# A change to a kernel

A Trainium2 kernel in raw Bass. Each change is traced through the code before it is run; then its result is given, and at the end why.

## The inputs

From the reference program:

~~~python
kernel_name = 'mk_flamingo_gated_d1_seqx_r4_eba8a0'
~~~

The reference program's inputs, by name, type and shape:

~~~text
x: float32 [2, 1024, 256]
ctx_1024: float32 [2, 77, 256]
g_xattn: float32 [1]
g_ffn: float32 [1]
L0_xattn_Wq: float32 [256, 256]
L0_xattn_bq: float32 [256]
L0_xattn_Wk: float32 [256, 256]
L0_xattn_bk: float32 [256]
L0_xattn_Wv: float32 [256, 256]
L0_xattn_bv: float32 [256]
L0_xattn_Wo: float32 [256, 256]
L0_xattn_bo: float32 [256]
L0_ffn_router_w: float32 [256, 8]
L0_ffn_w_in: float32 [8, 256, 256]
L0_ffn_b_in: float32 [8, 256]
L0_ffn_w_out: float32 [8, 256, 256]
L0_ffn_b_out: float32 [8, 256]
~~~

## The kernel

This version passes the check below. Parts that the changes do not touch are left out, as marked.

~~~python
from contextlib import ExitStack
import numpy as np
import concourse.bass as bass
from concourse import mybir
F32 = mybir.dt.float32
F32R = mybir.dt.float32r
F16 = mybir.dt.float16
I32 = mybir.dt.int32
U32 = mybir.dt.uint32
ALU = mybir.AluOpType
ACT = mybir.ActivationFunctionType
AX_X = mybir.AxisListType.X
P = 128
BATCH, SEQ, D = 2, 1024, 256
KV, NH, DH = 77, 16, 16
E, TOPK = 8, 2
TOK = BATCH * SEQ
TILES = TOK // P
BLK = 4
BLOCKS = TILES // BLK
BN = BLK * P
HH = NH // 2
HALF = HH * KV
CH = 5
CS = HALF // CH
CLEN = [CS] * (CH - 1) + [HALF - CS * (CH - 1)]
ROWS = [(0, 64), (0, 64), (0, P), (64, P), (64, P)]
UNITS = [(0, 3), (1, 4), (2,)]
ORDER = [k for unit in UNITS for k in unit]
CHEADS = [(CS * k // KV, (CS * k + CLEN[k] - 1) // KV + 1) for k in range(CH)]
MQ = 96
MH = 4
MCOLS = MQ + 2 * MH
VW = DH + 1
HT = TILES // BATCH
STAGES = [(0, 8), (8, 12), (12, 16)]
SIZE = [t1 - t0 for t0, t1 in STAGES]
GROUP = [0, 0, 1]
GT = [12, 4]
PAIRS = [GT[n] * P * TOPK for n in range(2)]
NT = [(PAIRS[n] - E) // P + E for n in range(2)]
JB = NT[0]
ALL = NT[0] + NT[1]
Q = TOPK * HT
SEGS = 3 * E
PACK = 8
WORDS = [-(-NT[n] // PACK) for n in range(2)]
LIST = WORDS[0] * PACK
XRING = 16
W = D + 1
XL = 8
HOLD = 13
YU = 5
YC_AT = JB + 9
COMBINE_AT = JB + 7
YRING = 16
EPS = 1e-5
AFTER = {
    "ranks_1": 0, "count_1": 0, "place_1": 1, "experts_1": 3, "split": 1, "project": 2, "residual": 3,
    "norm2": 5, "z2T": 6, "logits": 7, "take": 7, "exp": 7, "softmax_end": 8, "choose_0": 8, "choose_1": 9,
    "ranks": 10, "count": 10, "place": 11, "experts": 12,
}
def constants():
    p = np.arange(P)
    parts = {
        "ident": np.eye(P),
        "tri": (p[:, None] < p[None, :]),
        "mask_k": (p[:, None] // DH == np.arange(HH)[None, :]),
        "mask_v": np.stack([(CS * k + p)[:, None] // KV == np.arange(HH) for k in range(CH)], 1),
        "iota_t": np.broadcast_to(np.arange(LIST), (P, LIST)),
        "iota_e8": np.broadcast_to(np.arange(E) - E, (P, E)),
        "not_first_8": np.broadcast_to(np.arange(E * 8) % 8 != 0, (P, E * 8)),
        "not_first_4": np.broadcast_to(np.arange(E * 4) % 4 != 0, (P, E * 4)),
        "ones_s": np.ones((P, SEGS)),
        "step": np.broadcast_to(np.where(np.arange(SEGS) % E < E - 1, 1, 1 - E) * (np.arange(SEGS) < SEGS - 1),
                                (P, SEGS)),
        "bits": np.broadcast_to(float(E) ** (np.arange(LIST) % PACK), (P, LIST)),
        "out_row": p[:, None] + P * np.arange(TOPK * GT[0])[None, :],
        "ones_a": np.broadcast_to(((p == 0) | (p == 32))[:, None], (P, P)),
        "ones_b": np.broadcast_to(((p == 64) | (p == 96))[:, None], (P, P)),
        "sel": np.stack([(p[:, None] - MH * h == np.arange(HALF) // KV)
                         & (np.arange(HALF) // KV < MH)
                         | (p[:, None] - MQ - MH * h == np.arange(HALF) // KV - MH)
                         & (np.arange(HALF) // KV >= MH) for h in range(2)], 1),
    }
    place, cols, at = {}, [], 0
    for name, a in parts.items():
        a = np.asarray(a, np.float32).reshape(P, -1)
        place[name] = (at, at + a.shape[1])
        at += a.shape[1]
        cols.append(a)
    return np.ascontiguousarray(np.concatenate(cols, 1)), place
def empty_slots():
    t = np.zeros((NT[0] * P, W), np.float32)
    t[:, D] = PAIRS[0] + np.arange(NT[0] * P)
    return t
def build(nc, a, place):
    ctx = ExitStack()
    with ctx:
        early, late = ExitStack(), ExitStack()
        def sb(name, shape, dt, st=ctx):
            return st.enter_context(nc.sbuf_tensor(name, shape, dt))
        def sem(name):
            return ctx.enter_context(nc.semaphore(name))
        n_small = place["sel"][0]
        x_sb = sb("x_sb", [P, TILES, D], F32)
        cst = sb("cst", [P, n_small], F32)
        gates_in = sb("gates_in", [P, 2], F32)
        tg = sb("tg", [P, 2], F32)
        w_hi = [sb(f"w{n}_hi", [P, E * 2 * D], F32R) for n in ("in", "out")]
        w_lo = [sb(f"w{n}_lo", [P, E * 2 * D], F32R) for n in ("in", "out")]
        btab = sb("btab", [P, E * D], F32R)
        ones_a = sb("ones_a", [P, P], F32R)
        ones_b = sb("ones_b", [P, P], F32R)
        tri16 = sb("tri16", [P, 2, P], F16)
        lg = sb("lg", [P, TILES, E], F32)
        zT_hi = sb("zT_hi", [P, 2, BN], F32R)
        zT_lo = sb("zT_lo", [P, 2, BN], F32R)
        c_sb = sb("c_sb", [P, BLK, D], F32)
        wo_hi = sb("wo_hi", [P, 2, D], F32R)
        wo_lo = sb("wo_lo", [P, 2, D], F32R)
        obias = sb("obias", [P, D], F32R)
        stage = sb("stage", [P, 2, 2 * D], F32)
        bcol = sb("bcol", [P, 6], F32)
# ... lines 125 to 135 left out
        z2a = sb("z2a", [P, HT * W], F32)
        ptop = sb("ptop", [P, TOPK, TILES], F32)
        dst_i = sb("dst_i", [P, ALL], U32)
        pos_u = sb("pos_u", [P, len(STAGES), Q], U32)
        ex_i = sb("ex_i", [1, WORDS[0] + WORDS[1]], I32)
# ... lines 141 to 157 left out
        def setup_view(n):
            at[0] += n
            return prob[:, at[0] - n:at[0]]
# ... lines 161 to 167 left out
        def mo(name, shape, dt):
            return sb(name, shape, dt, late)
# ... lines 170 to 199 left out
        ex_f = mo("ex_f", [1, LIST], F32)
        xg = mo("xg", [P, XRING, W], F32)
        xT_hi = mo("xT_hi", [P, 2, D], F32R)
        xT_lo = mo("xT_lo", [P, 2, D], F32R)
# ... lines 204 to 209 left out
        def pair(name):
            return ctx.enter_context(nc.psum_tensor(name, [P, 2, 512], F32))
# ... lines 212 to 217 left out
        slots = [nc.dram_tensor(f"slots{n}", [NT[n] * P, W], F32, kind="Internal").ap() for n in range(2)]
        y_rows = [nc.dram_tensor(f"y_rows{n}", [PAIRS[0] + NT[n] * P, D], F32, kind="Internal").ap()
# ... lines 220 to 227 left out
        s_second = [sem(f"s_second{s}") for s in range(len(STAGES))]
        pos_ready, row_ready, dst_ready = sem("pos_ready"), sem("row_ready"), sem("dst_ready")
        s_xl = [sem(f"s_xl{r}") for r in range(XL)]
        s_ys = [sem(f"s_ys{r}") for r in range(YRING)]
# ... lines 232 to 236 left out
        k_ps, kt_ready, v_ps, v_raw, v_ready, warm_ready = sem("k_ps"), sem("kt_ready"), sem("v_ps"), sem("v_raw"), sem("v_ready"), sem("warm_ready")
        kh_ready, kl_ready, k1_ready, ones_ready = sem("kh_ready"), sem("kl_ready"), sem("k1_ready"), sem("ones_ready")
        bo_ps, ob_ready, cst_ready, m_zero = sem("bo_ps"), sem("ob_ready"), sem("cst_ready"), sem("m_zero")
        bst_zero, bst_used, btab_ready, stage_used = sem("bst_zero"), sem("bst_used"), sem("btab_ready"), sem("stage_used")
# ... lines 241 to 254 left out
        def c(name):
            lo, hi = place[name]
            return cst[:, lo:hi]
# ... lines 258 to 260 left out
        y_t = [y_rows[n][0:PAIRS[n], :].rearrange("(k b t p) d -> k b p t d", p=P, t=2, k=TOPK) for n in range(2)]
        z2 = [z[:].rearrange("p (t w) -> p t w", w=W) for z in (z2a, z2b)]
        brow = z2a[0:1, 5 * W:5 * W + D]
        def y_of(k, u):
            if u == YU:
                return z2a[:, k * 2 * D:(k + 1) * 2 * D].rearrange("p (t d) -> p t d", t=2)
            at = u if u < YU else u - YU - 1
            return yc[k][:, 2 * at:2 * at + 2, :]
        def z2_rows(b):
            return z2[b // 2][:, b % 2 * BLK:(b % 2 + 1) * BLK, 0:D]
        def xs(b):
            return x_sb[:, b * BLK:(b + 1) * BLK, :]
        def unit(blk, half):
            return (2 * blk + half) % 3
        block = ctx.enter_context(nc.Block())
        @block.sync
        def _(sp):
            def two(w):
                return w.rearrange("(k p) n -> p k n", p=P)
# ... lines 280 to 294 left out
            for g in range(2):
                sp.wait_ge(bst_zero, 1)
                if g:
                    sp.wait_ge(bst_used, 1)
                for row, name in ((0, "b_in"), (32, "b_in"), (64, "b_out"), (96, "b_out")):
                    sp.dma_start(z2a[row:row + 1, 0:BLK * D],
                                 a[name][:, g * BLK * D:(g + 1) * BLK * D]).then_inc(s_bst[g], 16)
            sp.wait_ge(wq_ready, 1)
# ... lines 303 to 312 left out
            def rows_sent(s):
                for h in range(2):
                    sp.wait_ge(s_first[s][h], 16 * (SIZE[s] // 2))
                sp.wait_ge(s_second[s], 16 * SIZE[s])
            def load_slots(j):
                n = int(j >= JB)
                l = j - n * JB
                if j == 0:
# ... lines 321 to 326 left out
                if j >= XL:
                    sp.wait_ge(xT_ps, j - XL + 1)
                if j >= XRING:
                    sp.wait_ge(dst_ready, j - XRING + 1)
                sp.dma_start(xg[:, j % XRING, :], slots[n][l * P:(l + 1) * P, :]).then_inc(s_xl[j % XL], 16)
            def load_outputs(n):
                for r in range(YRING):
                    sp.wait_ge(s_ys[r], 16 * len(range(r, (JB, ALL)[n], YRING)))
                for u in range(GT[n] // 2):
                    at = n * GT[0] // 2 + u
                    for k in range(TOPK):
                        sp.dma_start(y_of(k, at), y_t[n][k, u]).then_inc(s_yc[at], 16)
            def store(u):
                sp.wait_ge(out_ready, u + 1)
                sp.dma_start(out_t[u], x_sb[:, 2 * u:2 * u + 2, :]).then_inc(s_out, 16)
# ... lines 342 to 350 left out
            sp.wait_ge(s_out, 16 * TILES // 2)
        @block.gpsimd
        def _(pool):
            step = [0]
            def link(ins):
                step[0] += 1
                ins.then_inc(pool_step, 1)
                pool.wait_ge(pool_step, step[0])
            def inv_std(which, n, src, done):
                pool.wait_ge(src, n + 1)
                if which or n >= 3:
                    pool.wait_ge((z_ready, z2_ready)[which], n)
                link(nc.gpsimd.tensor_scalar(veps[:, which, :], mv[:, which, :, 1], EPS, None, ALU.add))
                link(nc.gpsimd.tensor_tensor(rstd[:, which, :], veps[:, which, :], half[:], ALU.pow))
                nc.gpsimd.tensor_tensor(nb[:, which, :], nm[:, which, :], rstd[:, which, :],
                                        ALU.mult).then_inc(done, 1)
            def split_weights(u0, u1):
                for u in range(u0, u1):
                    e, which = u // 2, u % 2
                    sl = slice(e * 2 * D, (e + 1) * 2 * D)
                    pool.wait_ge(s_stage[u % 2], 16 * (u // 2 + 1))
                    link(nc.gpsimd.tensor_copy(w_hi[which][:, sl], stage[:, u % 2, :]))
                    nc.gpsimd.tensor_tensor(w_lo[which][:, sl], stage[:, u % 2, :],
                                            w_hi[which][:, sl].bitcast(F32),
                                            ALU.subtract).then_inc(stage_used, 1)
            nc.gpsimd.memset(z2a[:, 0:BLK * D], 0.0).then_inc(bst_zero, 1)
            link(nc.gpsimd.memset(half[:], -0.5))
            nc.gpsimd.memset(obias[:].bitcast(F32), 0.0).then_inc(m_zero, 1)
            nc.gpsimd.memset(m_sb[:].bitcast(F32), 0.0).then_inc(m_zero, 1)
            nc.gpsimd.memset(mx[:], 0.0).then_inc(m_zero, 1)
            def key_blocks(b, part, dst, done):
                for h in range(2):
                    nc.gpsimd.tensor_tensor(
                        dst[b][:, h, :].rearrange("p (h n) -> p h n", n=KV),
                        part[:, h, b * KV:(b + 1) * KV].unsqueeze(1).broadcast_to([P, HH, KV]),
                        c("mask_k").unsqueeze(2).broadcast_to([P, HH, KV]), ALU.mult).then_inc(done, 1)
            link(nc.gpsimd.memset(vb[:], 0.0))
            inv_std(0, 0, var1, rstd1)
            pool.wait_ge(k_ps, 2)
            nc.gpsimd.memset(mx_first, 0.0).then_inc(m_zero, 1)
            pool.wait_ge(wq_h, 1)
            nc.gpsimd.tensor_tensor(wq_lo[:].rearrange("p k n -> p (k n)"), stage[:, 0, :],
                                    wq_hi[:].rearrange("p k n -> p (k n)").bitcast(F32),
                                    ALU.subtract).then_inc(wq_ready, 1)
            pool.wait_ge(s_cst, 16)
            pool.wait_ge(kt_ready, 1)
            key_blocks(0, kT_lo, kb_lo, kl_ready)
            mask_v = c("mask_v").rearrange("p (k h) -> p k h", h=HH)
            vb5 = vb[:].rearrange("p b a k (h w) -> p b a k h w", w=VW)
            for n in range(BATCH * CH):
                b, k = n // CH, n % CH
                pool.wait_ge(v_raw, n + 1)
                h0, h1 = CHEADS[k]
                nh = h1 - h0
                nc.gpsimd.tensor_tensor(
                    vb5[0:CLEN[k], b, :, k, h0:h1, 0:DH],
                    c_sb[0:CLEN[k], n % BLK, 0:2 * nh * DH].rearrange("p (a h w) -> p a h w", a=2, w=DH),
                    mask_v[0:CLEN[k], k, h0:h1].unsqueeze(1).unsqueeze(3).broadcast_to([CLEN[k], 2, nh, DH]),
                    ALU.mult).then_inc(v_ready, 1)
                if n == 3:
                    inv_std(0, 1, var1, rstd1)
            for b in range(BATCH):
                for h in range(2):
                    last = nc.gpsimd.tensor_copy(vb5[:, b, h, :, :, DH], mask_v)
            last.then_inc(v_ready, 1)
            key_blocks(1, kT_hi, kb_hi, k1_ready)
            key_blocks(1, kT_lo, kb_lo, k1_ready)
            for g in range(2):
                pool.wait_ge(s_bst[g], 64)
                sl = slice(g * BLK * D, (g + 1) * BLK * D)
                src = z2a[:, 0:BLK * D]
                link(nc.gpsimd.tensor_copy(btab[:, sl], src))
                for row in (32, 96):
                    last = nc.gpsimd.tensor_tensor(btab[row:row + 1, sl], src[row:row + 1, :],
                                                   btab[row:row + 1, sl].bitcast(F32), ALU.subtract)
                    if row == 32:
                        link(last)
                last.then_inc(bst_used, 1)
                pool.wait_ge(bst_used, g + 1)
            split_weights(0, 2)
            inv_std(0, 2, var1, rstd1)
            split_weights(2, 12)
            inv_std(0, 3, var1, rstd1)
            split_weights(12, 14)
            inv_std(1, 0, var2, rstd2)
            split_weights(14, 2 * E)
            inv_std(1, 1, var2, rstd2)
            def number_rows(s, k, h):
                t0, n = STAGES[s][0] % HT, SIZE[s] // 2
                pool.wait_ge(z2_ready, s + 2)
                if k:
                    pool.wait_ge(s_first[s][h], 16 * n)
                row = k * GT[GROUP[s]] + (0, 8, 0)[s] + h * n
                nc.gpsimd.tensor_copy(z2[int(s > 0)][:, t0 + h * n:t0 + (h + 1) * n, D:W],
                                      c("out_row")[:, row:row + n].unsqueeze(2)).then_inc(row_ready, 1)
            def send(s, k, t):
                q, h = k * SIZE[s] + t, 2 * t // SIZE[s]
                if q == 0:
                    pool.wait_ge(pos_ready, s + 1)
                    pool.wait_ge(s_fill[GROUP[s]], 16)
                if t % (SIZE[s] // 2) == 0:
                    pool.wait_ge(row_ready, 4 * s + 2 * k + h + 1)
                pool.indirect_dma_start(
                    out=slots[GROUP[s]], out_offset=bass.IndirectOffsetOnAxis(ap=pos_u[:, s, q:q + 1], axis=0),
                    in_=z2[int(s > 0)][:, STAGES[s][0] % HT + t, :], in_offset=None,
                ).then_inc(s_second[s] if k else s_first[s][h], 16)
            def scatter(j):
                pool.wait_ge(y_ready, j + 1)
                pool.wait_ge(dst_ready, j + 1)
                pool.indirect_dma_start(
                    out=y_rows[int(j >= JB)], out_offset=bass.IndirectOffsetOnAxis(ap=dst_i[:, j:j + 1], axis=0),
                    in_=y_sb[:, j % YRING, :], in_offset=None,
                ).then_inc(s_ys[j % YRING], 16)
            def send_stage(s):
                n = SIZE[s] // 2
                number_rows(s, 0, 0)
                number_rows(s, 0, 1)
                for t in range(SIZE[s]):
                    send(s, 0, t)
                for h in range(2):
                    number_rows(s, 1, h)
                    for t in range(h * n, (h + 1) * n):
                        send(s, 1, t)
                        if s == 0 and t == 2:
                            inv_std(1, 2, var2, rstd2)
            send_stage(0)
            send_stage(1)
            inv_std(1, 3, var2, rstd2)
            for j in range(HOLD):
                scatter(j)
            send_stage(2)
            for j in range(HOLD, ALL):
                scatter(j)
        @block.scalar
        def _(act):
            act.wait_ge(s_ctx, 16)
            for k in range(2):
                for b in range(BATCH):
                    last = nc.scalar.activation(
                        ctx_rep[:, k, b, :].rearrange("p (h n) -> p h n", h=HH),
                        ctxT[:, k, b * KV:(b + 1) * KV].unsqueeze(1).broadcast_to([P, HH, KV]), ACT.Copy)
            last.then_inc(rep_ready, 1)
            act.wait_ge(s_wq, 16)
            nc.scalar.activation(wq_hi[:].rearrange("p k n -> p (k n)"), stage[:, 0, :], ACT.Copy).then_inc(wq_h, 1)
            def split_z(b):
                act.wait_ge(zT_ps, 2 * b + 2)
                if b >= 3:
                    act.wait_ge(o_ps, 2)
                for k in range(2):
                    nc.scalar.activation(zT_hi[:, k, :], pG[:, k, :], ACT.Copy).then_inc(z_hi, 1)
            def split_q(b, h):
                act.wait_ge(q_ps, 2 * b + h + 1)
                if 2 * b + h >= 3:
                    act.wait_ge(s_ps, CH * (2 * b + h - 2))
                nc.scalar.activation(qT_hi[:, unit(b, h), :], pG[:, h, :], ACT.Identity,
                                     bias=bcol[:, h:h + 1]).then_inc(q_hi, 1)
            def negate_max(b, h):
                act.wait_ge(mT_ps, b + 2 if b else h + 1)
                first = b == 0 and h == 0
                src = pG if first else pM
                nc.scalar.activation(m_sb[0:MCOLS, int(first), :], src[0:MCOLS, 0, :], ACT.Copy,
                                     scale=-1.0).then_inc(m_ready, 1)
            def exp(b, s):
                h, k = s // CH, ORDER[s % CH]
                n = 2 * CH * b + s
                act.wait_ge(s_ps, n + 1)
                if b >= 1 and s % CH == 0:
                    act.wait_ge(pv_ps, BLK * (2 * (b - 1) + h + 1))
                at = (h * CH + k) * BN
                nc.scalar.activation(prob[0:CLEN[k], at:at + BN], pS[0:CLEN[k], n % 2, :],
                                     ACT.Exp).then_inc(exp_done, 1)
            def split_c(b):
                act.wait_ge(cT_ps, b + 1)
                act.wait_ge(q_ps, 6 if b < 2 else 2 * BLOCKS)
                nc.scalar.activation(zT_hi[:], pG[:], ACT.Copy).then_inc(c_hi, 1)
            def copy_z2(b):
                act.wait_ge(z2T_ps, b + 1)
                if b >= 1:
                    act.wait_ge(lg_ps, b)
                nc.scalar.activation(z2T[:], pL[b][:], ACT.Copy).then_inc(z2T_ready, 1)
            def scaled(which, src, dst, done):
                for i in range(BLK):
                    last = nc.scalar.activation(dst[:, i, :], src[:, i, :], ACT.Identity, bias=nb[:, which, i:i + 1],
                                                scale=rstd[:, which, i:i + 1])
                last.then_inc(done, 1)
            def norm1(b):
                act.wait_ge(rstd1, b + 1)
                act.wait_ge(zT_ps, 2 * b)
                scaled(0, xs(b), z_sb, z_ready)
            def norm2(b):
                act.wait_ge(rstd2, b + 1)
                if b == 0:
                    act.wait_ge(bst_used, 2)
                    act.wait_ge(ob_ready, 1)
                elif b == 2:
                    act.wait_ge(q_ps, 2 * BLOCKS)
                    act.wait_ge(zT_ps, 2 * BLOCKS)
                scaled(1, xs(b), z2_rows(b), z2_ready)
            def router_exp(n):
                act.wait_ge(dif_ready, n + 1)
                nc.scalar.activation(tmp[:, 0:SIZE[n], :], pr[:, 0:SIZE[n], :], ACT.Exp).then_inc(e_ready, 1)
            def take_v(n):
                k = n % CH
                act.wait_ge(v_ps, n + 1)
                if n >= BLK:
                    act.wait_ge(v_ready, n - BLK + 1)
                width = 2 * (CHEADS[k][1] - CHEADS[k][0]) * DH
                nc.scalar.activation(c_sb[0:CLEN[k], n % BLK, 0:width], pV[0:CLEN[k], n % 2, 0:width],
                                     ACT.Copy).then_inc(v_raw, 1)
            act.wait_ge(s_bias, 16)
            split_z(0)
            for n in range(3):
                take_v(n)
            split_q(0, 0)
            split_q(0, 1)
            act.wait_ge(s_sel, 16)
            nc.scalar.activation(sel[:].rearrange("p h n -> p (h n)"), sel_f, ACT.Copy).then_inc(cst_ready, 1)
            for n in range(3, 2 * CH):
                take_v(n)
            act.wait_ge(m_zero, 2)
            negate_max(0, 0)
            nc.scalar.activation(tri16[:, 0, :], c("tri"), ACT.Copy)
            nc.scalar.activation(ones_a[:], c("ones_a"), ACT.Copy)
            nc.scalar.activation(ones_b[:], c("ones_b"), ACT.Copy).then_inc(ones_ready, 1)
            act.wait_ge(s_wo, 16)
            nc.scalar.activation(wo_hi[:].rearrange("p k n -> p (k n)"), stage[:, 1, :], ACT.Copy).then_inc(wo_h, 1)
            act.wait_ge(s_brow, 32)
            nc.scalar.activation(tg[:], gates_in[:], ACT.Tanh).then_inc(tg_ready, 1)
            act.wait_ge(v_ps, BATCH * CH)
            act.wait_ge(cst_ready, 1)
            for b in range(2):
                for s in range(2 * CH):
                    exp(b, s)
                    if s == 1:
                        split_z(b + 1)
                    if s == 3:
                        split_q(b + 1, 0)
                    if b == 0 and s == 4:
                        negate_max(0, 1)
                    if s == 5:
                        act.dma_start(slots[b], a["empty"][0:NT[b] * P, :]).then_inc(s_fill[b], 16)
                    if s == 6:
                        split_q(b + 1, 1)
                    if s == 6 and b == 1:
                        split_c(0)
                    if b == 0 and s == 8:
                        norm1(2)
                negate_max(b + 1, 0)
            exp(2, 0)
            exp(2, 1)
            norm1(3)
            exp(2, 2)
            exp(2, 3)
            norm2(0)
            exp(2, 4)
            split_c(1)
            exp(2, 5)
            exp(2, 6)
            copy_z2(0)
            exp(2, 7)
            exp(2, 8)
            split_z(3)
            exp(2, 9)
            norm2(1)
            copy_z2(1)
            split_q(3, 0)
            split_q(3, 1)
            router_exp(0)
# ... lines 619 to 628 left out
            def x_high(j):
                act.wait_ge(xT_ps, j + 1)
                if j >= 2:
                    act.wait_ge(h_ps, j - 1)
                nc.scalar.activation(xT_hi[:, j % 2, :], pS[:, 0, 0:D], ACT.Copy).then_inc(x_hi, 1)
            def gelu(j):
                act.wait_ge(h_ps, j + 1)
                if j >= 2:
                    act.wait_ge(hT_ps, j - 1)
                nc.scalar.activation(h_sb[:, j % 2, :], pM[:, j % 2, 0:D],
                                     ACT.Gelu_apprx_tanh).then_inc(h_ready, 1)
            def h_high(j):
                act.wait_ge(hT_ps, j + 1)
                if j >= 2:
                    act.wait_ge(y_ps, j - 1)
                nc.scalar.activation(hT_hi[:, j % 2, :], pS[:, 1, 0:D], ACT.Copy).then_inc(h_hi, 1)
            def take_y(j):
                act.wait_ge(y_ps, j + 1)
                if j >= YRING:
                    act.wait_ge(s_ys[j % YRING], 16 * (j // YRING))
                nc.scalar.activation(y_sb[:, j % YRING, :], pV[:, j % 2, 0:D], ACT.Copy).then_inc(y_ready, 1)
            x_high(0)
            x_high(1)
# ... lines 652 to 669 left out
        def _(dve):
            step = [0]
            def link(ins):
                step[0] += 1
                ins.then_inc(dve_step, 1)
                dve.wait_ge(dve_step, step[0])
            def stats(which, src, done):
                for i in range(BLK):
                    last = nc.vector.bn_stats(st6[:, which, i, :], src[:, i, :])
                link(last)
                for i in range(BLK):
                    last = nc.vector.bn_aggr(mv[:, which, i, :], st6[:, which, i, :])
                link(last)
                nc.vector.tensor_scalar(nm[:, which, :], mv[:, which, :, 0], -1.0, None, ALU.mult).then_inc(done, 1)
            def stats1(b):
                dve.wait_ge(s_x[b], 16)
                if b >= 1:
                    dve.wait_ge(rstd1, b)
                stats(0, xs(b), var1)
            def norm1(b):
                dve.wait_ge(rstd1, b + 1)
                if b >= 1:
                    dve.wait_ge(zT_ps, 2 * b)
                for i in range(BLK):
                    last = nc.vector.tensor_scalar(z_sb[:, i, :], xs(b)[:, i, :], mv[:, 0, i, 0:1],
                                                   rstd[:, 0, i:i + 1], ALU.subtract, ALU.mult)
                last.then_inc(z_ready, 1)
            def split_z(b):
                for k in range(2):
                    dve.wait_ge(z_hi, 2 * b + k + 1)
                    nc.vector.tensor_tensor(zT_lo[:, k, :], pG[:, k, :], zT_hi[:, k, :].bitcast(F32),
                                            ALU.subtract).then_inc(z_lo, 1)
            def split_q(b, h):
                dve.wait_ge(q_hi, 2 * b + h + 1)
                u = unit(b, h)
                nc.vector.scalar_tensor_tensor(out=qT_lo[:, u, :], in0=pG[:, h, :], scalar=bcol[:, h:h + 1],
                                               in1=qT_hi[:, u, :].bitcast(F32), op0=ALU.add,
                                               op1=ALU.subtract).then_inc(q_lo, 1)
            def reduce_max(b, h, i):
                n = 8 * b + 4 * h + i
                if b >= 1 and n % 8 == 0:
                    dve.wait_ge(mT_ps, b + 1)
                if n == 0:
                    dve.wait_ge(m_zero, 4)
                dst = mx_first if n < 4 else mx
                for g in range(2):
                    dve.wait_ge(sm_ps, 2 * n + g + 1)
                    nc.vector.tensor_reduce(dst[:, i, MQ * g + MH * h:MQ * g + MH * (h + 1)],
                                            pM[:, g, 0:4 * KV].rearrange("p (h n) -> p h n", n=KV),
                                            AX_X, ALU.max).then_inc(sm_red, 1)
            def normalise_attention(b, h):
# ... lines 721 to 729 left out
                nc.vector.tensor_tensor(
                    c_sb[:, :, h * P:(h + 1) * P].rearrange("p t (h w) -> p t h w", w=DH),
                    v[:, :, :, 0:DH], rden[:].unsqueeze(3).broadcast_to([P, BLK, HH, DH]),
                    ALU.mult).then_inc(normed, 1)
            def split_c(b):
                dve.wait_ge(c_hi, b + 1)
                nc.vector.tensor_tensor(zT_lo[:], pG[:], zT_hi[:].bitcast(F32), ALU.subtract).then_inc(c_lo, 1)
            def residual(b):
                if b == 0:
                    dve.wait_ge(tg_ready, 1)
                dve.wait_ge(o_ps, b + 1)
                x4 = xs(b).rearrange("p (a t) d -> p a (t d)", a=2)
                nc.vector.scalar_tensor_tensor(out=x4, in0=pG[:], scalar=tg[:, 0:1], in1=x4,
                                               op0=ALU.mult, op1=ALU.add).then_inc(x1_ready, 1)
            def stats2(b):
                dve.wait_ge(x1_ready, b + 1)
                if b >= 1:
                    dve.wait_ge(rstd2, b)
                stats(1, xs(b), var2)
            def take_logits(b):
                dve.wait_ge(lg_ps, b + 1)
                nc.vector.tensor_copy(lg[:, b * BLK:(b + 1) * BLK, :].rearrange("p t e -> p (t e)"),
                                      pL[b][:, 0, 0:BLK * E]).then_inc(lg_ready, 1)
# ... lines 753 to 765 left out
            for h in range(2):
                nc.vector.tensor_tensor(
                    kb_hi[0][:, h, :].rearrange("p (h n) -> p h n", n=KV),
                    kT_hi[:, h, 0:KV].unsqueeze(1).broadcast_to([P, HH, KV]),
                    c("mask_k").unsqueeze(2).broadcast_to([P, HH, KV]), ALU.mult).then_inc(kh_ready, 1)
            stats1(1)
            split_q(0, 0)
# ... lines 773 to 790 left out
            def over_e(t, n):
                return t[:, 0:SIZE[n]].unsqueeze(2).broadcast_to([P, SIZE[n], E])
            def e8(n):
                return c("iota_e8").unsqueeze(1).broadcast_to([P, SIZE[n], E])
            def by_e(t, n):
                return t[:, 0:E * SIZE[n]].rearrange("p (e t) -> p e t", e=E)
            def softmax_start(n):
                dve.wait_ge(lg_ready, n + 2)
                logit = lg[:, STAGES[n][0]:STAGES[n][1], :]
                link(nc.vector.tensor_reduce(red1[:, 0:SIZE[n]], logit, AX_X, ALU.max))
                nc.vector.tensor_tensor(pr[:, 0:SIZE[n], :], logit, over_e(red1, n), ALU.subtract).then_inc(dif_ready, 1)
            def softmax_end(n):
                s = SIZE[n]
                dve.wait_ge(e_ready, n + 1)
                link(nc.vector.tensor_reduce(red1[:, 0:s], tmp[:, 0:s, :], AX_X, ALU.add))
                link(nc.vector.reciprocal(red2[:, 0:s], red1[:, 0:s]))
                link(nc.vector.tensor_tensor(pr[:, 0:s, :], tmp[:, 0:s, :], over_e(red2, n), ALU.mult))
# ... lines 808 to 820 left out
            def count(n):
                s = SIZE[n]
                ps = pR[n][:, 1, :]
                dve.wait_ge(rank_ps, n + 1)
                nc.vector.tensor_copy(rk[:, 0:s, :], ps[:, 0:s * E].rearrange("p (t e) -> p t e", e=E))
                nc.vector.tensor_copy(by_e(cnt, n), ps[:, s * E:2 * s * E].rearrange("p (t e) -> p e t", e=E)
                                      ).then_inc(rank_taken, 1)
                dve.wait_ge(rank_taken, n + 1)
                link(nc.vector.tensor_tensor_scan(inc[:, 0:E * s], c(f"not_first_{s}"), cnt[:, 0:E * s], 0.0,
                                                  ALU.mult, ALU.add))
                nc.vector.tensor_tensor(base[:, 0:E * s], inc[:, 0:E * s], cnt[:, 0:E * s], ALU.subtract)
                return by_e(inc, n)[:, :, s - 1]
            def ceil_tiles(src, to):
                link(nc.vector.tensor_scalar(nt_i[:, to:to + E], src, float(P - 1), None, ALU.add))
                link(nc.vector.tensor_scalar(nt_s[:, to:to + E], nt_i[:, to:to + E], 7, None, ALU.logical_shift_right))
                link(nc.vector.tensor_copy(nt[:, to:to + E], nt_s[:, to:to + E]))
            def segments(upto):
                link(nc.vector.tensor_tensor_scan(ends[:, 0:upto], c("ones_s")[:, 0:upto], seg[:, 0:upto], 0.0,
                                                  ALU.mult, ALU.add))
                link(nc.vector.tensor_tensor(starts[:, 0:upto], ends[:, 0:upto], seg[:, 0:upto], ALU.subtract))
            def count_first():
                got = count(0)
                nc.vector.tensor_copy(total[:], got)
                nc.vector.tensor_copy(nt_i[:, 0:E], got)
                link(nc.vector.tensor_scalar(nt_i[:, E:2 * E], got, float(P - 1), None, ALU.add))
                link(nc.vector.tensor_scalar(nt_s[:], nt_i[:], 7, None, ALU.logical_shift_right))
                link(nc.vector.tensor_copy(nt[:], nt_s[:]))
                nc.vector.tensor_copy(seg[:, 0:E], nt[:, 0:E])
                link(nc.vector.tensor_tensor(seg[:, E:2 * E], nt[:, E:2 * E], nt[:, 0:E], ALU.subtract))
                segments(2 * E)
                nc.vector.tensor_scalar(limit[:], ends[:, 0:2 * E], float(P), None, ALU.mult)
                link(nc.vector.tensor_tensor(lead[:], starts[:, E:2 * E], nt[:, 0:E], ALU.subtract))
                link(nc.vector.scalar_tensor_tensor(out=up[:], in0=lead[:], scalar=float(P), in1=total[:],
                                                    op0=ALU.mult, op1=ALU.add))
            def count_second():
                link(nc.vector.tensor_tensor(tot2[:], total[:], count(1), ALU.add))
                ceil_tiles(tot2[:], 0)
                link(nc.vector.tensor_tensor(seg[:, 2 * E:SEGS], nt[:, 0:E], nt[:, E:2 * E], ALU.subtract))
                segments(SEGS)
            def count_third():
                ceil_tiles(count(2), 0)
                nc.vector.tensor_copy(seg[:, 0:E], nt[:, 0:E])
                link(nc.vector.tensor_copy(nt[:, E:2 * E], nt[:, 0:E]))
                segments(E)
            def place_pairs(n):
# ... lines 866 to 868 left out
                if n == 1:
                    link(nc.vector.tensor_tensor(b_, up[:].unsqueeze(2).broadcast_to([P, E, s]), b_, ALU.add))
                else:
                    link(nc.vector.scalar_tensor_tensor(out=b_, in0=starts[:, 0:E].unsqueeze(2).broadcast_to([P, E, s]),
                                                        scalar=float(P), in1=b_, op0=ALU.mult, op1=ALU.add))
                if n < 2:
# ... lines 875 to 877 left out
                if n < 2:
                    over = [P, s, E]
                    link(nc.vector.tensor_tensor(g_, p_, limit[:, n * E:(n + 1) * E].unsqueeze(1).broadcast_to(over),
                                                 ALU.is_ge))
                    link(nc.vector.scalar_tensor_tensor(out=g_, in0=g_, scalar=float(P),
                                                        in1=jump[:].unsqueeze(1).broadcast_to(over),
                                                        op0=ALU.mult, op1=ALU.mult))
                    link(nc.vector.tensor_tensor(p_, p_, g_, ALU.add))
# ... lines 886 to 890 left out
            def experts(n):
# ... lines 892 to 894 left out
                l_, f_ = le[:, j0:j1, 0:segs], ex_f[:, j0:j1]
                link(nc.vector.tensor_tensor(l_, c("iota_t")[0:1, j0:j1].unsqueeze(2).broadcast_to(over),
                                             ends[0:1, 0:segs].unsqueeze(1).broadcast_to(over), ALU.is_ge))
                if n == 1:
                    link(nc.vector.tensor_tensor(l_, l_, c("step")[0:1, :].unsqueeze(1).broadcast_to(over), ALU.mult))
                link(nc.vector.tensor_reduce(f_, l_, AX_X, ALU.add))
                link(nc.vector.scalar_tensor_tensor(out=f_, in0=f_, scalar=float(E - 1),
# ... lines 902 to 907 left out
            def reduce_half(b, h):
                for i in range(BLK):
                    reduce_max(b, h, i)
# ... lines 911 to 925 left out
                stats1(b + 2)
                if b:
                    split_c(0)
                reduce_half(b + 1, 1)
                if b:
                    residual(0)
                    stats2(0)
                normalise_attention(b, 0)
            normalise_attention(1, 1)
            split_c(1)
            residual(1)
            stats2(1)
            take_logits(0)
            split_z(3)
            normalise_attention(2, 0)
            take_logits(1)
            split_q(3, 0)
            dve.wait_ge(s_ps, 2 * CH * (BLOCKS // BATCH))
            softmax_start(0)
            split_q(3, 1)
            softmax_end(0)
            reduce_max(3, 0, 0)
            reduce_max(3, 0, 1)
            choose(0, 0)
            reduce_max(3, 0, 2)
            reduce_max(3, 0, 3)
            choose(0, 1)
            reduce_max(3, 1, 0)
            reduce_max(3, 1, 1)
            count_first()
            reduce_max(3, 1, 2)
            reduce_max(3, 1, 3)
            place_pairs(0)
            normalise_attention(2, 1)
            experts(0)
            split_c(2)
            residual(2)
            stats2(2)
            normalise_attention(3, 0)
            normalise_attention(3, 1)
            def x_low(j):
                dve.wait_ge(x_hi, j + 1)
                nc.vector.tensor_tensor(xT_lo[:, j % 2, :], pS[:, 0, 0:D], xT_hi[:, j % 2, :].bitcast(F32),
                                        ALU.subtract).then_inc(x_lo, 1)
                nc.vector.tensor_copy(dst_i[:, j:j + 1], xg[:, j % XRING, D:W]).then_inc(dst_ready, 1)
            def h_low(j):
                dve.wait_ge(h_hi, j + 1)
                nc.vector.tensor_tensor(hT_lo[:, j % 2, :], pS[:, 1, 0:D], hT_hi[:, j % 2, :].bitcast(F32),
                                        ALU.subtract).then_inc(h_lo, 1)
            def combine(u, k):
                if k == 0:
                    dve.wait_ge(s_yc[u], 16 * TOPK)
                else:
                    dve.wait_ge(combined, u + 1)
                for t in (2 * u, 2 * u + 1):
                    last = nc.vector.scalar_tensor_tensor(
                        out=x_sb[:, t, :], in0=y_of(k, u)[:, t - 2 * u, :], scalar=ptop[:, k, t:t + 1],
                        in1=x_sb[:, t, :], op0=ALU.mult, op1=ALU.add)
                last.then_inc((combined, out_ready)[k], 1)
            def scale_top(n):
                top = ptop[:, :, n * GT[0]:n * GT[0] + GT[n]]
                link(nc.vector.tensor_scalar(top, top, tg[:, 1:2], None, ALU.mult))
            take_logits(2)
            softmax_start(1)
            x_low(0)
            softmax_end(1)
            choose(1, 0)
            choose(1, 1)
            x_low(1)
            for j in range(ALL + 2):
                if 1 <= j <= ALL:
                    h_low(j - 1)
                if j + 2 < ALL:
                    x_low(j + 2)
                if j == AFTER["count_1"]:
                    count_second()
                if j == AFTER["place_1"]:
                    place_pairs(1)
                if j == AFTER["experts_1"]:
                    experts(1)
                if j == AFTER["split"]:
                    split_c(3)
                if j == AFTER["residual"]:
                    residual(3)
                    stats2(3)
                if j == AFTER["take"]:
                    take_logits(3)
                    softmax_start(2)
                if j == AFTER["softmax_end"]:
# ... lines 1015 to 1036 left out
        def _(pe):
            def product(out, pairs, extra=None):
                for n, (l, r) in enumerate(pairs):
                    last = nc.tensor.matmul(out, l, r, start=(n == 0), stop=(n == len(pairs) - 1))
                return last
# ... lines 1042 to 1071 left out
            def make_q(b, h):
                pe.wait_ge(z_lo, 2 * b + 2)
                if b == 0:
                    pe.wait_ge(wq_ready, 1)
                cols = slice(h * P, (h + 1) * P)
                product(pG[:, h, :], [(w[:, k, cols], z[:, k, :]) for k in range(2) for w, z in
                                      ((wq_hi, zq_hi), (wq_hi, zq_lo), (wq_lo, zq_hi))]).then_inc(q_ps, 1)
# ... lines 1079 to 1096 left out
            def transpose_max(b):
                pe.wait_ge(sm_red, 16 * (b + 1))
                for i in range(BLK):
                    last = nc.tensor.transpose(pM[0:MCOLS, 0, i * P:(i + 1) * P], mx[:, i, :], ident)
                last.then_inc(mT_ps, 1)
            def transpose_first_max():
                pe.wait_ge(sm_red, 8)
                pe.wait_ge(q_lo, 2)
                for i in range(BLK):
                    last = nc.tensor.transpose(pG[0:MCOLS, 0, i * P:(i + 1) * P], mx_first[:, i, :], ident)
                last.then_inc(mT_ps, 1)
            def scores(b, h, unit_at):
# ... lines 1109 to 1114 left out
                    pe.wait_ge(cst_ready, 1)
                    pe.wait_ge(kl_ready, 2)
                if n >= 2:
                    pe.wait_ge(exp_done, n + len(chunks) - 2)
                u, kb = unit(b, h), b // 2
                m = m_sb[:, int(b == 0 and h == 0), :]
                terms = [(kb_hi[kb][:, h, :], qT_hi[:, u, :]), (kb_hi[kb][:, h, :], qT_lo[:, u, :]),
                         (kb_lo[kb][:, h, :], qT_hi[:, u, :]), (sel[:, h, :], m)]
                for t, (left, right) in enumerate(terms):
                    for a, k in enumerate(chunks):
                        r0, r1 = ROWS[k]
                        ins = nc.tensor.matmul(pS[0:CLEN[k], (n + a) % 2, :], left[r0:r1, k * CS:k * CS + CLEN[k]],
                                               right[r0:r1, :], start=(t == 0), stop=(t == len(terms) - 1))
                        if t == len(terms) - 1:
                            ins.then_inc(s_ps, 1)
            def weigh(b, h, i):
                n = 2 * b + h
                if i == 0:
                    pe.wait_ge(exp_done, 2 * CH * b + CH * (h + 1))
                    if n == 0:
                        pe.wait_ge(v_ready, BATCH * CH + 1)
                        pe.wait_ge(ob_ready, 1)
                    else:
                        pe.wait_ge(normed, n)
                off = (i % 2) * 256
                product(pV[:, i // 2, off:off + HH * VW],
                        [(prob[0:CLEN[k], (h * CH + k) * BN + i * P:(h * CH + k) * BN + (i + 1) * P],
                          vb[0:CLEN[k], b // 2, h, k, :]) for k in range(CH)]).then_inc(pv_ps, 1)
            def transpose_c(b):
                pe.wait_ge(normed, 2 * (b + 1))
                if b >= 1:
                    pe.wait_ge(x1_ready, b)
                if b == 2:
                    pe.wait_ge(rank_taken, 1)
                pe.wait_ge(q_lo, 6 if b < 2 else 2 * BLOCKS)
                for k in range(2):
                    for i in range(BLK):
                        last = nc.tensor.transpose(pG[:, k, i * P:(i + 1) * P],
                                                   c_sb[:, i, k * P:(k + 1) * P], ident)
                last.then_inc(cT_ps, 1)
            def project(b):
                pe.wait_ge(c_lo, b + 1)
                if b == 0:
                    pe.wait_ge(ob_ready, 1)
                    pe.wait_ge(ones_ready, 1)
                for i in range(BLK):
                    t = slice(i * P, (i + 1) * P)
                    last = product(pG[:, i // 2, (i % 2) * D:(i % 2 + 1) * D],
                                   [(z[:, k, t], w[:, k, :]) for k in range(2) for z, w in
                                    ((zq_hi, wo_hi), (zq_hi, wo_lo), (zq_lo, wo_hi))]
                                   + [(ones_a[:], obias[:])])
                last.then_inc(o_ps, 1)
            def transpose_z2(b):
                pe.wait_ge(z2_ready, b + 1)
                if b == 0:
                    pe.wait_ge(m_ready, 4)
                elif b == 1:
                    pe.wait_ge(lg_ready, 1)
                elif b == 2:
                    pe.wait_ge(m_ready, BLOCKS + 1)
                else:
                    pe.wait_ge(x1_ready, 4)
                for k in range(2):
                    for i in range(BLK):
                        last = nc.tensor.transpose(pL[b][:, k, i * P:(i + 1) * P],
                                                   z2_rows(b)[:, i, k * P:(k + 1) * P], ident)
                last.then_inc(z2T_ps, 1)
            def logits(b):
                pe.wait_ge(z2T_ready, b + 1)
                if b == 0:
                    pe.wait_ge(s_rw, 16)
                for i in range(BLK):
                    last = product(pL[b][:, 0, i * E:(i + 1) * E],
                                   [(z2T[:, k, i * P:(i + 1) * P], rw[:, k, :]) for k in range(2)])
                last.then_inc(lg_ps, 1)
            def ranks(n):
                pe.wait_ge(m_done, n + 1)
                if n == 0:
                    pe.wait_ge(q_lo, 2 * BLOCKS)
                if n == 1:
                    pe.wait_ge(normed, 2 * BLOCKS)
                w = SIZE[n] * E
                m = m16[:, 0:SIZE[n], :].rearrange("p t e -> p (t e)")
                nc.tensor.matmul(pR[n][:, 1, 0:w], tri16[:, 0, :], m, start=True, stop=True)
                nc.tensor.matmul(pR[n][:, 1, w:2 * w], tri16[:, 1, :], m, start=True,
                                 stop=True).then_inc(rank_ps, 1)
            zq_hi, zq_lo = zT_hi, zT_lo
            def make_v(n):
                b, k = n // CH, n % CH
                if n == 0:
                    pe.wait_ge(rep_ready, 1)
                    pe.wait_ge(s_wv, 16)
                if n >= 2:
                    pe.wait_ge(v_raw, n - 1)
                h0, h1 = CHEADS[k]
                product(pV[0:CLEN[k], n % 2, 0:2 * (h1 - h0) * DH].rearrange("p (a v) -> p a v", a=2),
                        [(ctx_rep[:, kk, b, k * CS:k * CS + CLEN[k]],
                          wv_sb[:, kk, :].rearrange("p (a v) -> p a v", a=2)[:, :, h0 * DH:h1 * DH])
                         for kk in range(2)]).then_inc(v_ps, 1)
# ... lines 1214 to 1326 left out
            def transpose_x(j):
                pe.wait_ge(s_xl[j % XL], 16 * (j // XL + 1))
                if j >= 1:
                    pe.wait_ge(x_lo, j)
                else:
                    pe.wait_ge(exp_done, 2 * CH * BLOCKS)
                for k in range(2):
                    last = nc.tensor.transpose(pS[:, 0, k * P:(k + 1) * P],
                                               xg[:, j % XRING, k * P:(k + 1) * P], ident)
                last.then_inc(xT_ps, 1)
            def layer(out, hi, lo, w, e, ones):
                pairs = [(ones[:], btab[:, bass.ds(e * D, D)])]
                for k in range(2):
                    w_h = w_hi[w][:, bass.ds(e * 2 * D + k * D, D)]
                    w_l = w_lo[w][:, bass.ds(e * 2 * D + k * D, D)]
                    cols = slice(k * P, (k + 1) * P)
                    pairs += [(hi[:, cols], w_h), (lo[:, cols], w_h), (hi[:, cols], w_l)]
                return product(out, pairs)
            def first(j, e):
                pe.wait_ge(x_lo, j + 1)
                if j == 0:
                    pe.wait_ge(lg_ready, 3)
                if j >= 2:
                    pe.wait_ge(h_ready, j - 1)
                layer(pM[:, j % 2, 0:D], xT_hi[:, j % 2, :], xT_lo[:, j % 2, :], 0, e,
                      ones_a).then_inc(h_ps, 1)
            def transpose_h(j):
                pe.wait_ge(h_ready, j + 1)
                if j >= 1:
                    pe.wait_ge(h_lo, j)
                for k in range(2):
                    last = nc.tensor.transpose(pS[:, 1, k * P:(k + 1) * P],
                                               h_sb[:, j % 2, k * P:(k + 1) * P], ident)
                last.then_inc(hT_ps, 1)
            def second(j, e):
                pe.wait_ge(h_lo, j + 1)
                if j >= 2:
                    pe.wait_ge(y_ready, j - 1)
                if j == 0:
                    pe.wait_ge(normed, 2 * BLOCKS)
                if j == 1:
                    pe.wait_ge(rank_taken, 2)
                layer(pV[:, j % 2, 0:D], hT_hi[:, j % 2, :], hT_lo[:, j % 2, :], 1, e,
                      ones_b).then_inc(y_ps, 1)
            pe.wait_ge(stage_used, 2 * E)
            pe.wait_ge(bst_used, 2)
# ... lines 1373 to 1376 left out
            for j in range(ALL + 2):
                if j < ALL:
                    n = int(j >= JB)
                    l = j - n * JB
                    if j in (0, PACK, JB):
# ... lines 1382 to 1403 left out
def kernel(**inputs):
    import concourse.bacc as _bacc
    from concourse.bass_utils import run_bass_kernel_spmd as _run
    def rows(name, *shape):
        return np.ascontiguousarray(np.asarray(inputs[name]).reshape(shape))
    def turned(name):
        return np.ascontiguousarray(np.asarray(inputs[name]).T)
    const, place = constants()
    g = [np.asarray(inputs[n]).reshape(1, 1) for n in ("g_xattn", "g_ffn")]
    arrays = {
        "x": rows("x", TOK, D),
        "ctx_t": np.ascontiguousarray(np.asarray(inputs["ctx_1024"]).reshape(BATCH * KV, D).T),
        "wq_t": turned("L0_xattn_Wq"), "wk_t": turned("L0_xattn_Wk"),
        "wv_t": turned("L0_xattn_Wv"), "wo_t": turned("L0_xattn_Wo"),
        "bcol": np.ascontiguousarray(np.concatenate(
            [np.asarray(inputs[f"L0_xattn_b{n}"]).reshape(2, P) for n in "qkv"]).T),
        "bo": rows("L0_xattn_bo", 1, D),
        "gates": np.ascontiguousarray(np.tile(np.concatenate(g, 1), (P, 1))),
# ... lines 1422 to 1427 left out
    aps = {n: nc.dram_tensor(f"in_{n}", v.shape, mybir.dt.from_np(v.dtype), kind="ExternalInput").ap()
           for n, v in arrays.items()}
    aps["out"] = nc.dram_tensor("out_0", (TOK, D), F32, kind="ExternalOutput").ap()
# ... lines 1431 to 1434 left out
~~~

## The check

Each version is built for the chip and then run in the instruction-level simulator with its race detector on. The run must end, and the outputs must be finite and agree with the reference within bounds. A version can fail by a data race, a semaphore race, a deadlock, NaN or inf, wrong values, a read of memory that it has not written, or a refusal by the build. The simulator fills memory that was never written with NaN and refuses most reads of bytes that still belong to an earlier tile. The race detector takes semaphore waits and drains, with what follows from them, as order. Queue order serves between TensorE's matmuls and transposes, except in the row-tile case below; on another engine it does not order a compute instruction's write after an earlier compute instruction's read, whatever the distance. It also counts as data races, when nothing orders them, two engines on one PSUM bank and 32-partition quadrant, reads included; two matmuls from different row tiles of one tiling mode into one bank and quadrant; and two Pool instructions in which different Q7 cores both read or both write the same 16 partitions, the cores being counted from each operand's start partition. A wait on an engine's compute instruction covers its earlier compute instructions. Most reads of SBUF or PSUM bytes last written under another tensor's name are refused, padding included.

## Change 1, to the kernel above

~~~diff
--- before.py
+++ after.py
@@ -46,8 +46,8 @@
 PACK = 8
 WORDS = [-(-NT[n] // PACK) for n in range(2)]
 LIST = WORDS[0] * PACK
-XRING = 16
-W = D + 1
+XRING = 15
+W = D + 16
 XL = 8
 HOLD = 13
 YU = 5
@@ -76,8 +76,6 @@
                                 (P, SEGS)),
         "bits": np.broadcast_to(float(E) ** (np.arange(LIST) % PACK), (P, LIST)),
         "out_row": p[:, None] + P * np.arange(TOPK * GT[0])[None, :],
-        "ones_a": np.broadcast_to(((p == 0) | (p == 32))[:, None], (P, P)),
-        "ones_b": np.broadcast_to(((p == 64) | (p == 96))[:, None], (P, P)),
         "sel": np.stack([(p[:, None] - MH * h == np.arange(HALF) // KV)
                          & (np.arange(HALF) // KV < MH)
                          | (p[:, None] - MQ - MH * h == np.arange(HALF) // KV - MH)
@@ -428,6 +426,11 @@
                 last.then_inc(bst_used, 1)
                 pool.wait_ge(bst_used, g + 1)
             split_weights(0, 2)
+            nc.gpsimd.memset(ones_a[:].bitcast(F32), 0.0)
+            link(nc.gpsimd.memset(ones_b[:].bitcast(F32), 0.0))
+            for ones, row in ((ones_a, 0), (ones_a, 32), (ones_b, 64), (ones_b, 96)):
+                nc.gpsimd.memset(ones[row:row + 1, :].bitcast(F32), 1.0).then_inc(ones_ready, 1)
+            pool.wait_ge(ones_ready, 4)
             inv_std(0, 2, var1, rstd1)
             split_weights(2, 12)
             inv_std(0, 3, var1, rstd1)
@@ -441,7 +444,7 @@
                 if k:
                     pool.wait_ge(s_first[s][h], 16 * n)
                 row = k * GT[GROUP[s]] + (0, 8, 0)[s] + h * n
-                nc.gpsimd.tensor_copy(z2[int(s > 0)][:, t0 + h * n:t0 + (h + 1) * n, D:W],
+                nc.gpsimd.tensor_copy(z2[int(s > 0)][:, t0 + h * n:t0 + (h + 1) * n, D:D + 1],
                                       c("out_row")[:, row:row + n].unsqueeze(2)).then_inc(row_ready, 1)
             def send(s, k, t):
                 q, h = k * SIZE[s] + t, 2 * t // SIZE[s]
@@ -570,8 +573,6 @@
             act.wait_ge(m_zero, 2)
             negate_max(0, 0)
             nc.scalar.activation(tri16[:, 0, :], c("tri"), ACT.Copy)
-            nc.scalar.activation(ones_a[:], c("ones_a"), ACT.Copy)
-            nc.scalar.activation(ones_b[:], c("ones_b"), ACT.Copy).then_inc(ones_ready, 1)
             act.wait_ge(s_wo, 16)
             nc.scalar.activation(wo_hi[:].rearrange("p k n -> p (k n)"), stage[:, 1, :], ACT.Copy).then_inc(wo_h, 1)
             act.wait_ge(s_brow, 32)
@@ -967,7 +968,7 @@
                 dve.wait_ge(x_hi, j + 1)
                 nc.vector.tensor_tensor(xT_lo[:, j % 2, :], pS[:, 0, 0:D], xT_hi[:, j % 2, :].bitcast(F32),
                                         ALU.subtract).then_inc(x_lo, 1)
-                nc.vector.tensor_copy(dst_i[:, j:j + 1], xg[:, j % XRING, D:W]).then_inc(dst_ready, 1)
+                nc.vector.tensor_copy(dst_i[:, j:j + 1], xg[:, j % XRING, D:D + 1]).then_inc(dst_ready, 1)
             def h_low(j):
                 dve.wait_ge(h_hi, j + 1)
                 nc.vector.tensor_tensor(hT_lo[:, j % 2, :], pS[:, 1, 0:D], hT_hi[:, j % 2, :].bitcast(F32),
@@ -1156,7 +1157,7 @@
                 pe.wait_ge(c_lo, b + 1)
                 if b == 0:
                     pe.wait_ge(ob_ready, 1)
-                    pe.wait_ge(ones_ready, 1)
+                    pe.wait_ge(ones_ready, 4)
                 for i in range(BLK):
                     t = slice(i * P, (i + 1) * P)
                     last = product(pG[:, i // 2, (i % 2) * D:(i % 2 + 1) * D],
~~~

### Trace

1. The hunks, in order.
- `XRING` 16→15, `W` 257→272: touches `xg`, `z2a`, `z2b`, `slots`, `empty_slots`, `brow`, the `z2` views, `send`, `load_slots`.
- `constants()` loses `ones_a` and `ones_b`: `cst` shrinks by 256 columns and `place["sel"]` shifts.
- Pool gains two zero memsets and four row memsets on `ones_a`/`ones_b`; each row memset increments `ones_ready`; Pool then waits for `ones_ready` ≥ 4.
- `number_rows` writes `D:D + 1` instead of `D:W`.
- ACT loses the two copies into `ones_a`/`ones_b` and the single `ones_ready` increment. No wait line goes with them.
- `x_low` reads `D:D + 1` instead of `D:W`.
- `project(0)` waits for `ones_ready` ≥ 4.

2. Who writes each column of a `z2` row? With `W = 272` a row has columns 0..255 (data), 256 (row number) and 257..271 (new). `scaled(1, xs(b), z2_rows(b), z2_ready)` writes `0:D`. `number_rows` now writes column 256 only. In the passing version `D:W` was that one column, so a row was fully written. No printed line writes 257..271 as such. The reader is `send`: `in_=z2[int(s > 0)][:, STAGES[s][0] % HT + t, :]`, the full width of 272 elements, unchanged.

3. Do other writers of `z2a` cover those columns? `z2a` is `[P, HT * W]` = 8 × 272 = 2176 elements. Printed writers before `send_stage(0)`:
- `memset(z2a[:, 0:BLK * D], 0.0)` and the bias DMAs: flat 0..1023.
- `brow = z2a[0:1, 5 * W:5 * W + D]`: partition 0, flat 1360..1615, which is row 5, columns 0..255. It covers no padding.

Padding of row t lies at flat 272t+257 .. 272t+271:
- t=0: 257..271, t=1: 529..543, t=2: 801..815, all below 1024, so written under the name `z2a` (zeros or bias values).
- t=3: row starts at 816, padding 1073..1087, above 1023.
- t=4: 1345..1359, ending one element before `brow`.
- t=7: 2161..2175.

`y_of(k, YU)` writes `z2a` flat 0..1023 again, late in `load_outputs`, and also stops short of 1073. So rows 3..7 of `z2a` keep 15 columns per partition that no printed line writes.

4. Stage 0 by hand. `SIZE[0] = 8`, `STAGES[0][0] % HT = 0`, source `z2[0]`. `send_stage(0)` runs `number_rows(0,0,0)` (rows 0..3, column 256), `number_rows(0,0,1)` (rows 4..7), then `send(0, 0, t)` for t = 0..7. Sends t=0,1,2 read only written bytes. Send t=3 reads flat 816..1087 on all 128 partitions, of which 1073..1087 have no writer under `z2a`. Stages 1 and 2 read `z2b` rows 0..3 and 4..7; its allocation is in left-out lines, and the printed writers are again only `0:D` and column 256. The diff adds no memset for either tensor, and the passing version had no padding to clear. If `z2b` or `z2a` overlays bytes of an earlier tensor, the check refuses the read, padding included; if the bytes are fresh, the DMA reads memory the kernel never wrote. This does not depend on the schedule.

5. Could that read stay harmless to the values? The padding would travel to `slots` columns 257..271, then `sp.dma_start(xg[:, j % XRING, :], slots[n][...])` copies it into `xg`. `transpose_x` reads `xg[..., k*P:(k+1)*P]` for k = 0, 1, columns 0..255, and `x_low` reads column 256. No compute instruction consumes 257..271, so NaN fill would not reach an output. `empty_slots()` builds `[NT[0]*P, W]` zeros, so the fill DMA writes whole rows of `slots` and is consistent with the new width. The only fault here is the read itself in step 4.

6. The new Pool memsets: are they ordered? `memset(ones_a, 0.0)` has no increment; `link(memset(ones_b, 0.0))` increments `pool_step` and waits. The check states that a wait on an engine's compute instruction covers its earlier compute instructions, so both zero fills precede the row memsets. The two fills touch different tensors. The row memsets write `ones_a` partition 0, `ones_a` partition 32, `ones_b` partition 64, `ones_b` partition 96, with nothing between them. Counted from each operand's start partition, each one-partition write falls to the first core, and the four lie in the 16-partition groups 0, 2, 4 and 6. No two of them share a group, so the Q7 rule finds no pair. The instruction before them is the `tensor_tensor` into `w_lo[1]` from `split_weights(0, 2)`, on all 128 partitions from partition 0, as are the zero fills; the `link` covers it. After them `pool.wait_ge(ones_ready, 4)` orders the writes at partitions 32, 64 and 96 against the full-width instructions of `inv_std(0, 2, ...)`.

7. Legality and values. The operands are SBUF, which GpSimd can write, and `.bitcast(F32)` on an F32R tensor is the form already used for `obias` and `m_sb`. Start partitions are 0, 32, 64, 96. The contents equal the removed constants: rows 0 and 32 of `ones_a` and rows 64 and 96 of `ones_b` hold 1.0, the rest 0.0. Whether the build accepts an F32R matmul operand whose last writer is an F32 memset of 1.0, the Trainium skill does not say; the small risk stays open.

8. `ones_ready`. Four increments from one engine; printed waits are Pool at 4 and PE at 4, each the full count, so only one set of increments meets them. The removed increment also signalled ACT's earlier `tri16[:, 0, :]` copy to PE. `ranks` is still behind it: PE waits on `exp_done` in `weigh`, and the exps come later on ACT, so that wait covers the copy. `layer` reads `ones_a`/`ones_b` on PE after the wait in `project(0)`. Any other waiter on `ones_ready` would sit in left-out lines and is not guessed at.

9. A cycle? `project(0)` now needs Pool to pass `v_raw` 10, the `s_bst` loop and `split_weights(0, 2)`. Pool's next instruction is `inv_std(0, 2)`, which produces `rstd1` 3 for ACT's `norm1(2)` inside block 0's exps, well before `split_c(0)`, whose `c_hi` leads to `c_lo` and `project(0)`. The passing version therefore already had Pool beyond this point before `project(0)`. The new Pool wait depends only on Pool's own memsets, which leaves no cycle.

10. `XRING = 15`. `NT = [31, 15]`, `ALL = 46`. Load j=15 reuses slot 0 and waits `xT_ps` ≥ 8 (covers `transpose_x(0)`) and `dst_ready` ≥ 1 (the read of slot 0). Load j=30: slot 0, `dst_ready` ≥ 16, the read for j=15. Load j=45: slot 0, `dst_ready` ≥ 31, `xT_ps` ≥ 38. Both readers of the previous occupant are covered on every trip. Part of `load_slots` is left out.

11. Space per partition: `cst` −1024 B; `xg` 16×257×4 = 16448 → 15×272×4 = 16320, −128 B; `z2a` +480 B, and `z2b` the same if shaped alike. The net is a decrease.

12. Weighing. The memsets, the semaphore and the ring close on printed lines. A build refusal (step 7) would come first but has little support. The certain finding is the full-width `send` of rows whose columns 257..271 have no writer, first met at `send(0, 0, 3)`. A pass remains possible only if the simulator lets a DMA move unwritten bytes, since step 5 shows no compute use. The forecast is a refused read of unwritten memory.

Verdict before the run: it reads memory that it has not written, or goes out of bounds (chance of passing: 24 in 100).

### Result

The version read memory that it had not written, or went out of bounds.

~~~text
RuntimeError: Attempt to read data for sbuf tensor z2a (id: 38) accessed memory that's partially uninitialized
~~~

## Trying a fix

Steps 2 to 4 found this fault: the message's `z2a` is the source that `send` reads 272 columns wide, with 257..271 of rows 3..7 unwritten. `number_rows` must fill `D:W`; it precedes every `send` and also serves `z2b`.

~~~diff
--- before.py
+++ after.py
@@ -445,6 +445,7 @@
                     pool.wait_ge(s_first[s][h], 16 * n)
                 row = k * GT[GROUP[s]] + (0, 8, 0)[s] + h * n
-                nc.gpsimd.tensor_copy(z2[int(s > 0)][:, t0 + h * n:t0 + (h + 1) * n, D:D + 1],
-                                      c("out_row")[:, row:row + n].unsqueeze(2)).then_inc(row_ready, 1)
+                nc.gpsimd.tensor_copy(z2[int(s > 0)][:, t0 + h * n:t0 + (h + 1) * n, D:W],
+                                      c("out_row")[:, row:row + n].unsqueeze(2).broadcast_to([P, n, W - D])
+                                      ).then_inc(row_ready, 1)
             def send(s, k, t):
                 q, h = k * SIZE[s] + t, 2 * t // SIZE[s]
~~~

Both halves are numbered before the first `send` of a stage, so columns 256..271 are written and `row_ready` keeps its counts. The rewrite for `k` = 1 still waits for `s_first`, which covers reads of the padding. Column 256 keeps its value and no printed compute line reads 257..271. The remaining risk is the left-out placement of `z2b`, `yc` and the other overlays under the wider rows and 15 slots; a pass is more likely. Chance of passing: 77 in 100.

The patched version passed the check.

The pass confirms that the unwritten padding was the fault the check met. The patch cures it by writing columns 256..271 before each `send`; it was not run on a chip. It adds no wait and keeps the wider rows, the 15 slots and the memsets. It gives up only the narrowed write in `number_rows`. The forecast's doubt about `z2b` and `yc` rested on left-out lines. The same line serves `z2b`, so no second place needs mending.

## Why change 1 failed

The rule comes from the check and its result: a read of unwritten bytes can be refused, and a DMA's source counts, since `send` is the only printed reader of columns 257..271 in rows 3..7 of `z2a`. In the passing kernel `W = D + 1` made `D:W` exactly column 256, so `scaled` and `number_rows` together wrote every row in full.

By the printed code only the checker objects: the stale columns would travel to `slots` and `xg`, where `transpose_x` reads columns 0..255 and `x_low` column 256 (not run on a chip).

The trace in hindsight. Step 4 decided it, on the offsets of step 3; both hold.

The result, taken with the repair, settles step 12's doubt: the simulator refuses a DMA read of unwritten bytes. The patched version keeps the memsets, `ones_ready` at 4 and `XRING = 15` and passes. That settles step 7's build doubt and, for the simulator, steps 6, 8, 9 and 10. Steps 8 and 10 rested partly on left-out lines, and step 11 guessed the shape of `z2b`.

To carry over. When a change widens a row with padding, list the readers that take the full row, DMA sources included, and find an earlier writer for each padding column of each row they read.
